# A change to a kernel

A Trainium2 kernel in raw Bass. Each change is traced through the code before it is run; then its result is given, and at the end why.

## The inputs

From the reference program:

~~~python
kernel_name = 'mk_flamingo_gated_d2_seqx_r4_8d3de0'
~~~

The reference program's inputs, by name, type and shape:

~~~text
x: float32 [16, 256, 256]
ctx_1024: float32 [16, 256, 256]
g_xattn: float32 [2]
g_ffn: float32 [2]
L0_xattn_Wq: float32 [256, 256]
L0_xattn_Wk: float32 [256, 256]
L0_xattn_Wv: float32 [256, 256]
L0_ffn_gate_w: float32 [32, 256]
L0_ffn_e_bias: float32 [32]
L0_ffn_up_w: float32 [32, 128, 256]
L0_ffn_down_w: float32 [32, 256, 128]
L0_ffn_shared_up_w: float32 [512, 256]
L0_ffn_shared_down_w: float32 [256, 512]
L1_xattn_wq: float32 [256, 256]
L1_xattn_bq: float32 [256]
L1_xattn_wk: float32 [256, 256]
L1_xattn_bk: float32 [256]
L1_xattn_wv: float32 [256, 256]
L1_xattn_bv: float32 [256]
L1_xattn_wo: float32 [256, 256]
L1_xattn_bo: float32 [256]
L1_ffn_W_fc: float32 [1024, 256]
L1_ffn_W_proj: float32 [256, 1024]
~~~

## The kernel

This version passes the check below. Parts that the changes do not touch are left out, as marked.

~~~python
from contextlib import ExitStack
import numpy as np
import concourse.bass as bass
from concourse import mybir
F32 = mybir.dt.float32
F16 = mybir.dt.float16
ALU = mybir.AluOpType
ACT = mybir.ActivationFunctionType
AX_X = mybir.AxisListType.X
P = 128
NB, SEQ, D = 16, 256, 256
DT = D // P
PAIR = 2
T = PAIR * SEQ
TT = T // P
GROUPS = NB // PAIR
EXPERTS, SHARED = 32, 4
CHUNKS = EXPERTS + SHARED
FC = 8
TOP_GROUPS, TOP_K = 4, 6
EXPERT_GROUPS = 8
ROUTED_SCALE = 2.5
HEADS, HD = 16, 16
STEPS, BETA, THRESHOLD = 5, 0.9, 1.0
EPS = 1e-5
SX = 16.0
SW = 256.0
SR = 8.0
SV = 16.0
SM = 16.0
SF = 1.0 / 16.0
BIG = 1.0e30
WEIGHTS = {}
def pack(part, sizes):
    at = 0
    for name, n in sizes:
        WEIGHTS[name] = (part, at, n)
        at += n
    return at
STAGES = 3
_cols = (pack(0, (("wq0", DT * D), ("wk0", DT * D), ("wv0", DT * D), ("gate", DT * EXPERTS),
# ... lines 42 to 50 stand in the diff
                  ("decay", 2 * SEQ), ("den", P), ("pick", EXPERTS)):
    CONSTS[_name] = (CCOLS, _n)
    CCOLS += _n
HEAD = 4
class Signal:
    def __init__(self, sem, events):
        self.sem = sem
        self.events = list(events)
    def at(self, g, event):
        return HEAD + g * len(self.events) + self.events.index(event) + 1
def wait(eng, sem, value):
    if not isinstance(value, int) or value > 0:
        eng.wait_ge(sem, value)
class Banks:
    def __init__(self, banks, full, read, steps):
        self.banks, self.full, self.read, self.steps = banks, full, read, list(steps)
    def bank(self, step):
        return self.banks[self.steps.index(step) % len(self.banks)]
    def reader(self, step):
        return self.read[self.steps.index(step) % len(self.banks)]
    def full_at(self, g, step):
        return g * len(self.steps) + self.steps.index(step) + 1
    def read_at(self, g, step, done=1):
        k, n = self.steps.index(step), len(self.banks)
        return HEAD + g * len(range(k % n, len(self.steps), n)) + k // n + done
    def wait_free(self, eng, g, step):
        wait(eng, self.reader(step), self.read_at(g, step, 0))
    def wait_full(self, eng, g, step):
        eng.wait_ge(self.full, self.full_at(g, step))
    def wait_read(self, eng, g, step):
        eng.wait_ge(self.reader(step), self.read_at(g, step))
def constants():
    c = np.zeros((P, CCOLS), np.float32)
# ... lines 84 to 89 left out
    scale = scale_vec[None, :] ** (pos / np.float32(512.0))[:, None]
    freqs = np.float32(1.0) / np.float32(10000.0) ** (np.arange(half, dtype=np.float32) / np.float32(half))
    angle = pos[:, None] * freqs[None, :]
    undo = np.float32(SR / (SX * SW))
    put("cq", (np.cos(angle) * scale * undo).T)
    put("sq", (np.sin(angle) * scale * undo).T)
    put("ck", (np.cos(angle) * (1.0 / scale) * undo).T)
    put("sk", (np.sin(angle) * (1.0 / scale) * undo).T)
# ... lines 98 to 107 left out
    return c
def build(nc, x, ctx, gates, weights0, weights1, consts, ebias, bqk, bv, bo, x_mid, den_mid, out):
    with ExitStack() as whole:
        sem = lambda name: whole.enter_context(nc.semaphore(name))
        psum = [whole.enter_context(nc.psum_tensor(f"bank{b}", [P, 512], F32)) for b in range(8)]
        def sb(name, shape, dt=F32, to=whole):
            return to.enter_context(nc.sbuf_tensor(name, shape, dt))
        w1_hi, w1_lo = (sb(f"w1_{n}", [P, WCOLS[1]], F16) for n in ("hi", "lo"))
        table = sb("table", [P, CCOLS])
        pick16 = sb("pick16", [P, EXPERTS], F16)
        minus_half = sb("minus_half", [P, TT])
        gate_in = sb("gate_in", [P, 4])
        tanh_g = sb("tanh_g", [P, 4])
        step_of = sb("step_of", [P, 4])
        bias_e = sb("bias_e", [P, EXPERTS])
        bias_qk = sb("bias_qk", [P, 4])
        bias_v = sb("bias_v", [P, D])
        bias_o = sb("bias_o", [P, D])
        def const(name):
            o, n = CONSTS[name]
            return table[:, o:o + n]
        ident = const("ident")
        layer0 = whole.enter_context(ExitStack())
        w0_hi, w0_lo = (sb(f"w0_{n}", [P, WCOLS[0]], F16, layer0) for n in ("hi", "lo"))
        w_hi, w_lo = (w0_hi, w1_hi), (w0_lo, w1_lo)
        def weight(part, name, start, n):
            layer, at, _ = WEIGHTS[name]
            return part[layer][:, at + start:at + start + n]
        loaded = [sem(f"weights_loaded{i}") for i in range(STAGES)]
        consts_in = sem("consts_in")
        tanh_done = sem("tanh_done")
        setup_done = sem("setup_done")
# ... lines 140 to 148 stand in the diff
                               (bias_e[:, :], ebias.partition_broadcast(P)),
                               (bias_v[:, :], bv.partition_broadcast(P)),
                               (bias_o[:, :], bo.partition_broadcast(P)),
# ... lines 152 to 177 stand in the diff
                dve.wait_ge(consts_in, 6 * 16)
                nc.vector.tensor_copy(pick16[:, :], const("pick")).then_inc(setup_done, 1)
                dve.wait_ge(tanh_done, 1)
# ... lines 181 to 195 stand in the diff
            todo = [ab for a_hi, a_lo, b_hi, b_lo in pairs for ab in parts3(a_hi, a_lo, b_hi, b_lo)]
            for n, (a, b) in enumerate(todo):
                mm = pe.matmul(dst, a, b, start=n == 0, stop=n == len(todo) - 1)
            return mm
        def run(main, *sides):
            never = 1000
            slots = [next(side, never) for side in sides]
            def until(now):
                for n, side in enumerate(sides):
                    while slots[n] <= now:
                        slots[n] = next(side, never)
            for now, _ in enumerate(main):
                until(now)
            until(never - 1)
        def transposes(pe, bank, src, dt):
            for tt in range(TT):
                mm = pe.transpose(bank[:, tt * P:(tt + 1) * P], src[:, tt, dt * P:(dt + 1) * P], ident)
            return mm
        with ExitStack() as first:
            x_tok = [sb(f"x_tok{p}", [P, TT, D], to=first) for p in range(2)]
            ctx_tok = sb("ctx_tok", [P, TT, D], to=first)
            xn = sb("xn", [P, TT, D], to=first)
            stats = sb("stats", [P, TT, 6], to=first)
            moments = sb("moments", [P, TT, 2], to=first)
            var_eps = sb("var_eps", [P, TT], to=first)
            rstd = sb("rstd", [P, TT], to=first)
            xt_hi, xt_lo = (sb(f"xt_{n}", [P, DT, T], F16, first) for n in ("hi", "lo"))
            ct_hi, ct_lo = (sb(f"ct_{n}", [P, DT, T], F16, first) for n in ("hi", "lo"))
            rot = {s: sb(f"rot_{s}", [P, 4, T], to=first) for s in "qk"}
            rot_hi = {s: sb(f"rot_hi_{s}", [P, 2, T], F16, first) for s in "qk"}
            rot_lo = {s: sb(f"rot_lo_{s}", [P, 2, T], F16, first) for s in "qk"}
            v_hi, v_lo = (sb(f"v_{n}", [P, TT, D], F16, first) for n in ("hi", "lo"))
            sc_f = rot["q"][:, 2:4, :].rearrange("p b (k q) -> p b k q", k=2)
# ... lines 229 to 234 left out
            pair_hi = sb("pair_hi", [P, TT * EXPERT_GROUPS, 2], to=first)
            pair_lo = sb("pair_lo", [P, TT * EXPERT_GROUPS, 2], to=first)
            best = sb("best", [P, 3, TT * EXPERT_GROUPS], to=first)
            g_pad = sb("g_pad", [P, TT, 12], to=first)
            g_out = sb("g_out", [P, TT, 12], to=first)
            top8 = sb("top8", [P, TT, 8], to=first)
            g_mask = sb("g_mask", [P, TT, EXPERT_GROUPS], to=first)
            e_pad = sb("e_pad", [P, TT, EXPERTS + 2], to=first)
            e_out = sb("e_out", [P, TT, EXPERTS + 2], to=first)
            chosen = sb("chosen", [P, TT, EXPERTS], to=first)
            total = sb("total", [P, TT], to=first)
            combine = sb("combine", [P, TT, EXPERTS], to=first)
            comb_t = [sb(f"comb_t{p}", [96, T], F16, first) for p in range(2)]
            relu = sb("relu", [P, 2, T], to=first)
            gated = sb("gated", [P, 2, T], to=first)
            hid = sb("hid", [P, 3, T], to=first)
            hid_hi, hid_lo = (sb(f"hid_{n}", [P, 3, T], F16, first) for n in ("hi", "lo"))
            acc, hbank, cbank = psum[0:2], psum[2:4], psum[4]
            STEP0 = ["ctx0", "ctx1", "k0", "k1", "v0", "v1", "x0", "x1", "q0", "q1", "s0", "s1", "o0", "o1",
                     "f0", "f1", "logits", "logits_t", "comb_t"]
            FILL = {"ctx0": 0, "ctx1": 0, "k0": 2, "k1": 3, "v0": 4, "v1": 5, "x0": 7, "x1": 7, "q0": 9, "q1": 10,
                    "s0": 14, "s1": 15, "o0": 18, "o1": 19, "f0": 23, "f1": 23, "logits": 25, "logits_t": 27,
                    "comb_t": 35}
            ring = Banks(psum[5:8], sem("a_bank_full"), [sem(f"a_bank_read{b}") for b in range(3)], STEP0)
            x_in = [sem(f"a_x_in{p}") for p in range(2)]
            x_out = [sem(f"a_x_out{p}") for p in range(2)]
            ctx_in = sem("a_ctx_in")
            norm = Signal(sem("a_norm"), [f"{n}{k}" for k in range(2) for n in ("var", "xn")])
            rsqrt = Signal(sem("a_rsqrt"), ["0", "1"])
            hi_done = Signal(sem("a_hi_done"), ["ctx0", "ctx1", "v0", "k", "v1", "x0", "x1", "q", "s0", "s1",
                                                "f0", "f1", "comb"])
            lo_done = Signal(sem("a_lo_done"), ["k", "q", "s0", "s1"])
            turned = Signal(sem("a_turned"), ["k", "q"])
# ... lines 268 to 273 stand in the diff
            gated_done = Signal(sem("a_gated_done"), range(EXPERTS))
            hid_done = Signal(sem("a_hid_done"), range(CHUNKS))
            hid_hi_done = Signal(sem("a_hid_hi_done"), range(CHUNKS))
            hid_lo_done = Signal(sem("a_hid_lo_done"), range(CHUNKS))
            down_done = Signal(sem("a_down_done"), range(CHUNKS))
            x_done = Signal(sem("a_x_done"), [0, 1])
            def previous(sig, g, k):
                return HEAD + g * len(sig.events) + k + 1
            block = first.enter_context(nc.Block())
            def attend_sp(sp, i, j):
                p = j
                wait(sp, x_out[p], 16 * i)
                sp.dma_start(x_tok[p][:, :, :], x[2 * i + j]).then_inc(x_in[p], 16)
                g = 2 * i + j
                if not isinstance(g, int) or g > 0:
                    ring.wait_full(sp, g - 1, "ctx1")
                sp.dma_start(ctx_tok[:, :, :], ctx[2 * i + j]).then_inc(ctx_in, 16)
            def attend_pe(pe, i, j):
                p, g = j, 2 * i + j
                def fill(step):
                    ring.wait_free(pe, g, step)
                    return ring.bank(step)
                def project(s, a_hi, a_lo, src):
                    for m in range(2):
                        yield FILL[f"{s}{m}"]
                        b = fill(f"{s}{m}")
                        for dt in range(DT):
                            ring.wait_read(pe, g, f"{src}{dt}")
                        product(pe, b[:, :], [(weight(w_hi, f"w{s}0", dt * D + m * P, P),
                                               weight(w_lo, f"w{s}0", dt * D + m * P, P),
                                               a_hi[:, dt, :], a_lo[:, dt, :]) for dt in range(DT)]) \
                            .then_inc(ring.full, 1)
                yield FILL["ctx0"]
# ... lines 307 to 310 left out
                for n in range(2):
                    yield FILL[f"v{n}"]
                    b = fill(f"v{n}")
                    for half in range(2):
                        tt = 2 * n + half
                        mm = product(pe, b[:, half * D:(half + 1) * D],
                                     [(ct_hi[:, dt, tt * P:(tt + 1) * P], ct_lo[:, dt, tt * P:(tt + 1) * P],
                                       weight(w_hi, "wv0", dt * D, D), weight(w_lo, "wv0", dt * D, D))
# ... lines 319 to 325 left out
                for b in range(PAIR):
                    yield FILL[f"s{b}"]
                    bank = fill(f"s{b}")
                    pe.wait_ge(lo_done.sem, lo_done.at(g, "q"))
# ... lines 330 to 336 left out
                for b in range(PAIR):
# ... lines 338 to 340 left out
                    pe.wait_ge(lo_done.sem, lo_done.at(g, f"s{b}"))
# ... lines 342 to 354 left out
                product(pe, bank[0:EXPERTS, :], [(weight(w_hi, "gate", dt * EXPERTS, EXPERTS),
                                                  weight(w_lo, "gate", dt * EXPERTS, EXPERTS),
# ... lines 357 to 372 left out
            def attend_act(act, i, j):
                p, g = j, 2 * i + j
                def high(step, hi, scale):
                    yield FILL[step]
                    ring.wait_full(act, g, step)
                    nc.scalar.activation(hi, ring.bank(step)[:, :], ACT.Copy, scale=scale).then_inc(hi_done.sem, 1)
                def high_turned(s):
                    act.wait_ge(turned.sem, turned.at(g, s))
                    nc.scalar.activation(rot_hi[s][:, :, :], rot[s][:, 0:2, :], ACT.Copy).then_inc(hi_done.sem, 1)
                for dt in range(DT):
                    yield from high(f"ctx{dt}", ct_hi[:, dt, :], SX)
                yield from high("v0", v_hi[:, 0:2, :], SV / (SX * SW))
                yield FILL["k1"] + 2
                high_turned("k")
                yield from high("v1", v_hi[:, 2:4, :], SV / (SX * SW))
# ... lines 388 to 391 left out
                for b in range(PAIR):
                    yield FILL[f"s{b}"] + 1
                    ring.wait_read(act, g, f"s{b}")
                    nc.scalar.activation(sc_hi[:, b, :, :], sc_f[:, b, :, :], ACT.Copy).then_inc(hi_done.sem, 1)
# ... lines 396 to 403 left out
                nc.scalar.activation(comb_t[p][0:EXPERTS, :], ring.bank("comb_t")[0:EXPERTS, :], ACT.Copy) \
                  .then_inc(hi_done.sem, 1)
            def moments_of(dve, sig, src):
                for tt in range(TT):
                    nc.vector.bn_stats(stats[:, tt, :], src[:, tt, :])
# ... lines 409 to 413 left out
            def normalise(dve, sig, k, rs, g, src):
                dve.wait_ge(rs.sem, rs.at(g, f"{k}"))
                for tt in range(TT):
                    ins = nc.vector.tensor_scalar(xn[:, tt, :], src[:, tt, :], moments[:, tt, 0:1], rstd[:, tt:tt + 1],
                                                  ALU.subtract, ALU.mult)
                ins.then_inc(sig.sem, 1)
            def low_of_bank(dve, rg, sig, g, step, key, hi, lo, scale, cols=slice(None), rows=slice(None)):
                dve.wait_ge(sig.sem, sig.at(g, key))
                nc.vector.scalar_tensor_tensor(out=lo, in0=rg.bank(step)[rows, cols], scalar=scale, in1=hi,
                                               op0=ALU.mult, op1=ALU.subtract).then_inc(rg.reader(step), 1)
            def attend_dve(dve, i, j):
                p, g = j, 2 * i + j
                def low(step, hi, lo, scale):
                    yield FILL[step]
                    low_of_bank(dve, ring, hi_done, g, step, step, hi, lo, scale)
                def turn(s):
                    cos = const(f"c{s}").unsqueeze(1).to_broadcast([P, PAIR, SEQ])
                    sin = const(f"s{s}").unsqueeze(1).to_broadcast([P, PAIR, SEQ])
                    for m, (fa, fb) in enumerate(((cos, sin), (sin, cos))):
                        yield FILL[f"{s}{m}"]
                        ring.wait_full(dve, g, f"{s}{m}")
                        src = ring.bank(f"{s}{m}")[:, :].rearrange("p (b t) -> p b t", b=PAIR)
                        for n, f in enumerate((fa, fb)):
                            ins = nc.vector.tensor_tensor(
                                rot[s][:, 2 * m + n, :].rearrange("p (b t) -> p b t", b=PAIR), src, f, ALU.mult)
                        ins.then_inc(ring.reader(f"{s}{m}"), 1)
                def values(n):
                    yield from low(f"v{n}", v_hi[:, 2 * n:2 * n + 2, :].rearrange("p t d -> p (t d)"),
                                   v_lo[:, 2 * n:2 * n + 2, :].rearrange("p t d -> p (t d)"), SV / (SX * SW))
# ... lines 443 to 458 left out
                for b in range(PAIR):
                    yield FILL[f"s{b}"]
                    ring.wait_full(dve, g, f"s{b}")
                    nc.vector.tensor_tensor(sc_f[:, b, :, :].rearrange("p k q -> p (k q)"), ring.bank(f"s{b}")[:, :],
                                            const("decay"), ALU.mult).then_inc(ring.reader(f"s{b}"), 1)
                for b in range(PAIR):
                    yield FILL[f"s{b}"] + 2
                    dve.wait_ge(hi_done.sem, hi_done.at(g, f"s{b}"))
                    nc.vector.tensor_tensor(sc_lo[:, b, :, :], sc_f[:, b, :, :], sc_hi[:, b, :, :], ALU.subtract) \
                      .then_inc(lo_done.sem, 1)
                for b in range(PAIR):
# ... lines 470 to 472 left out
                    nc.vector.scalar_tensor_tensor(out=xs, in0=ring.bank(f"o{b}")[:, :], scalar=step_of[:, 0:1], in1=xs,
                                                   op0=ALU.mult, op1=ALU.add).then_inc(ring.reader(f"o{b}"), 1)
# ... lines 475 to 484 left out
                nc.vector.tensor_scalar(logit_t[:, :], ring.bank("logits")[0:EXPERTS, :], -1 / (SX * SW), 88.0,
                                        ALU.mult, ALU.min).then_inc(ring.reader("logits"), 1)
                for n, _ in enumerate(router(dve, g)):
# ... lines 488 to 491 left out
            def low_of_turned(dve, g, s):
                dve.wait_ge(hi_done.sem, hi_done.at(g, s))
                nc.vector.tensor_tensor(rot_lo[s][:, :, :], rot[s][:, 0:2, :], rot_hi[s][:, :, :], ALU.subtract) \
                  .then_inc(lo_done.sem, 1)
            def router(dve, g):
# ... lines 497 to 524 left out
                for tt in range(TT):
                    ins = V.tensor_tensor(e_pad[:, tt, 0:EXPERTS].rearrange("p (g f) -> p g f", f=4),
                                          biased[:, tt, :].rearrange("p (g f) -> p g f", f=4),
                                          g_mask[:, tt, :].unsqueeze(2).to_broadcast([P, EXPERT_GROUPS, 4]), ALU.mult)
# ... lines 529 to 537 left out
                done(V.scalar_tensor_tensor(out=chosen[:, :, :], in0=e_out[:, :, 0:EXPERTS], scalar=-BIG,
                                            in1=score[:, :, :], op0=ALU.is_equal, op1=ALU.mult))
# ... lines 540 to 542 left out
                V.scalar_tensor_tensor(out=combine[:, :, :], in0=chosen[:, :, :], scalar=ROUTED_SCALE,
                                            in1=total[:, :].unsqueeze(2).to_broadcast([P, TT, EXPERTS]),
                                            op0=ALU.mult, op1=ALU.mult).then_inc(combined.sem, 1)
            def attend_pool(pool, i, j):
# ... lines 547 to 551 left out
                def turn(s):
                    for m in range(2):
                        ring.wait_read(pool, g, f"{s}{m}")
                    nc.gpsimd.tensor_tensor(rot[s][:, 0, :], rot[s][:, 0, :], rot[s][:, 2, :], ALU.subtract)
                    nc.gpsimd.tensor_tensor(rot[s][:, 1, :], rot[s][:, 1, :], rot[s][:, 3, :], ALU.add) \
# ... lines 557 to 565 left out
            def experts_pe(pe, i, j):
                p, g = j, 2 * i + j
                def up(e):
                    wait(pe, relu_done.sem, previous(relu_done, g, e - 2))
                    product(pe, hbank[e % 2][:, :],
                            [(weight(w_hi, "up", (e * DT + dt) * P, P), weight(w_lo, "up", (e * DT + dt) * P, P),
                              xf_hi[p][:, dt, :], xf_lo[p][:, dt, :]) for dt in range(DT)]).then_inc(up_done.sem, 1)
                def spread(e):
                    wait(pe, gated_done.sem, previous(gated_done, g, e - 1))
                    pe.matmul(cbank[:, :], pick16[0:96, e:e + 1].to_broadcast([96, P]), comb_t[p][:, :],
                              start=True, stop=True).then_inc(cb_done.sem, 1)
                def down(e):
                    pe.wait_ge(hid_lo_done.sem, hid_lo_done.at(g, e))
                    if e == 0:
                        wait(pe, x_done.sem, previous(x_done, g, -1))
                    for tt in range(TT):
                        hi, lo = (h[:, e % 3, tt * P:(tt + 1) * P] for h in (hid_hi, hid_lo))
                        for n, (a, b) in enumerate(parts3(hi, lo, weight(w_hi, "down", e * D, D),
                                                          weight(w_lo, "down", e * D, D))):
# ... lines 585 to 600 left out
            def experts_act(act, i, j):
                g = 2 * i + j
                for e in range(CHUNKS + 1):
                    if e < CHUNKS:
                        act.wait_ge(up_done.sem, up_done.at(g, e))
                        wait(act, hid_done.sem, previous(hid_done, g, e - 2))
                        nc.scalar.activation(relu[:, e % 2, :], hbank[e % 2][:, :], ACT.Relu, scale=1 / (SX * SW)) \
                          .then_inc(relu_done.sem, 1)
                    if e >= 1:
                        act.wait_ge(hid_done.sem, hid_done.at(g, e - 1))
                        wait(act, down_done.sem, previous(down_done, g, e - 4))
                        nc.scalar.activation(hid_hi[:, (e - 1) % 3, :], hid[:, (e - 1) % 3, :], ACT.Copy) \
                          .then_inc(hid_hi_done.sem, 1)
                    yield
            def experts_dve(dve, i, j):
                p, g = j, 2 * i + j
                for e in range(CHUNKS + 1):
                    if e < EXPERTS:
                        dve.wait_ge(relu_done.sem, relu_done.at(g, e))
                        dve.wait_ge(cb_done.sem, cb_done.at(g, e))
                        wait(dve, hid_done.sem, previous(hid_done, g, e - 2))
                        nc.vector.tensor_tensor(gated[:, e % 2, :], relu[:, e % 2, :], cbank[:, :], ALU.mult) \
                          .then_inc(gated_done.sem, 1)
                    if e >= 1:
                        dve.wait_ge(hid_hi_done.sem, hid_hi_done.at(g, e - 1))
                        nc.vector.tensor_tensor(hid_lo[:, (e - 1) % 3, :], hid[:, (e - 1) % 3, :],
                                                hid_hi[:, (e - 1) % 3, :], ALU.subtract).then_inc(hid_lo_done.sem, 1)
                    yield
                dve.wait_ge(down_done.sem, down_done.at(g, CHUNKS - 1))
                for n in range(2):
                    xs = x_tok[p][:, 2 * n:2 * n + 2, :].rearrange("p t d -> p (t d)")
                    nc.vector.scalar_tensor_tensor(out=xs, in0=acc[n][:, :], scalar=step_of[:, 1:2], in1=xs,
                                                   op0=ALU.mult, op1=ALU.add).then_inc(x_done.sem, 1)
                yield
            def experts_pool(pool, i, j):
                g = 2 * i + j
                for e in range(CHUNKS):
                    if e < EXPERTS:
                        pool.wait_ge(gated_done.sem, gated_done.at(g, e))
                    else:
                        pool.wait_ge(relu_done.sem, relu_done.at(g, e))
                    wait(pool, hid_lo_done.sem, previous(hid_lo_done, g, e - 3))
                    by = gated if e < EXPERTS else relu
                    nc.gpsimd.tensor_tensor(hid[:, e % 3, :], relu[:, e % 2, :], by[:, e % 2, :], ALU.mult) \
                      .then_inc(hid_done.sem, 1)
                    yield
            def experts_sp(sp, i, j):
# ... lines 648 to 654 stand in the diff
                    for j in range(2):
# ... lines 656 to 662 stand in the diff
                attend_sp(sp, 0, 1)
                with sp.Fori(0, GROUPS // 2 - 1) as i:
# ... lines 665 to 672 stand in the diff
            def _(pe):
                pe.wait_ge(preset, 1)
# ... lines 675 to 681 stand in the diff
                    nc.vector.memset(comb_t[p][64:96, :], 0.0)
# ... lines 683 to 689 stand in the diff
                          hid_done, hid_hi_done, hid_lo_done, down_done, x_done):
                    pool.sem_inc(s.sem, HEAD)
                for s in ring.read:
                    pool.sem_inc(s, HEAD)
                both(pool, attend_pool, experts_pool)
        layer0.close()
        with ExitStack() as second:
            x_tok = sb("x1_tok", [P, TT, D], to=second)
            x_res = [sb(f"x1_res{p}", [P, TT, D], to=second) for p in range(2)]
            ctx_tok = sb("ctx1_tok", [P, TT, D], to=second)
            xn = sb("xn1", [P, TT, D], to=second)
            stats = sb("stats1", [P, TT, 6], to=second)
            moments = sb("moments1", [P, TT, 2], to=second)
            var_eps = sb("var_eps1", [P, TT], to=second)
            rstd = sb("rstd1", [P, TT], to=second)
            xt_hi, xt_lo = (sb(f"xt1_{n}", [P, DT, T], F16, second) for n in ("hi", "lo"))
            ct_hi, ct_lo = (sb(f"ct1_{n}", [P, DT, T], F16, second) for n in ("hi", "lo"))
            qk = sb("qk", [P, 2, T], to=second)
            qk_hi, qk_lo = ([sb(f"qk_{n}{p}", [P, 4, T], F16, second) for p in range(2)] for n in ("hi", "lo"))
            v_one = [sb(f"v_one{p}", [P, TT, HEADS, 2 * HD], to=second) for p in range(2)]
            q_stack, k_stack = ([sb(f"{n}_stack{b}", [P, HEADS, SEQ], F16, second) for b in range(PAIR)] for n in "qk")
            row_max = sb("row_max", [P, 2, HEADS], to=second)
            max_hi, max_lo = (sb(f"max_{n}", [HEADS, SEQ], F16, second) for n in ("hi", "lo"))
            NPR = 4
            prob = sb("prob", [P, NPR, 2, SEQ], to=second)
            mixed = sb("mixed", [P, 2, 2 * SEQ], to=second)
            den = sb("den_rows", [P, 4 * 4 * SEQ // P], to=second)
            den_inv = sb("den_inv", [P, 4 * 4 * SEQ // P], to=second)
            inverse = sb("inverse", [P, 2, 2 * SEQ], to=second)
            att = sb("att", [P, 2, 2 * SEQ], to=second)
            att_hi, att_lo = (sb(f"att_{n}", [P, 4, SEQ], F16, second) for n in ("hi", "lo"))
            proj = sb("proj", [P, 2, D], to=second)
            xf_hi, xf_lo = (sb(f"xf1_{n}", [P, DT, T], F16, second) for n in ("hi", "lo"))
# ... lines 723 to 731 left out
            MAX = tuple(b * ROW for b in range(PAIR))
            TURN = tuple(b * ROW + HEADS for b in range(PAIR))
# ... lines 734 to 740 left out
            MIXED = tuple((b + 2) * ROW for b in range(PAIR))
# ... lines 742 to 787 left out
            def exists(g, first=0):
                return not isinstance(g, int) or first <= g < GROUPS
            def groups(eng, front_of, attention_of, tail_of):
                def beside(g, p):
                    sides = [tail_of(eng, g - turn, (p + turn) % 2, turn)
                             for turn in range(TAIL_TURNS, 0, -1) if exists(g - turn)]
                    if exists(g + 1):
                        sides.append(front_of(eng, g + 1, 1 - p))
                    run(attention_of(eng, g, p), *sides)
                run(iter(()), front_of(eng, 0, 0))
                for g in range(TAIL_TURNS):
                    beside(g, g % 2)
                with eng.Fori(0, (GROUPS - 1 - TAIL_TURNS) // 2) as i:
                    for k in range(TAIL_TURNS, TAIL_TURNS + 2):
                        beside(i * 2 + k, k % 2)
                for g in range(GROUPS - 1, GROUPS + TAIL_TURNS):
# ... lines 804 to 832 left out
            def _(sp):
# ... lines 834 to 860 left out
                with sp.Fori(0, (GROUPS - 1 - TAIL_TURNS) // 2) as i:
                    for k in range(TAIL_TURNS, TAIL_TURNS + 2):
                        beside(i * 2 + k, k % 2)
                for g in range(GROUPS - 1, GROUPS + 3):
                    beside(g, g % 2)
                sp.wait_ge(x_out, HEAD + 16 * GROUPS)
            def front_pe(pe, g, p):
# ... lines 868 to 875 left out
                def project(s, a_hi, a_lo, src):
                    for m in range(2):
                        yield FRONT[f"{s}{m}"]
                        b = fill(f"{s}{m}")
                        front.wait_read(pe, g, f"{src}1")
                        product(pe, b[:, :], [(weight(w_hi, f"w{s}1", dt * D + m * P, P),
                                               weight(w_lo, f"w{s}1", dt * D + m * P, P),
# ... lines 883 to 890 left out
                for n in range(2):
                    yield FRONT[f"v{n}"]
                    b = fill(f"v{n}")
                    for half in range(2):
                        tt = 2 * n + half
                        mm = product(pe, b[:, half * D:(half + 1) * D],
                                     [(ct_hi[:, dt, tt * P:(tt + 1) * P], ct_lo[:, dt, tt * P:(tt + 1) * P],
                                       weight(w_hi, "wv1", dt * D, D), weight(w_lo, "wv1", dt * D, D))
                                      for dt in range(DT)])
                    mm.then_inc(front.full, 1)
            def attention_pe(pe, g, p):
# ... lines 902 to 938 left out
                for s in range(SLOTS):
                    b, h = divmod(s, ROW)
                    before = (g, p, 0) if b == 1 else (g - 1, 1 - p, 1)
                    if exists(before[0]) and h in heads:
                        scores(before[0], before[2], h)
                    if exists(before[0]) and h - MIX_LAG in heads:
                        mix(*before, h - MIX_LAG)
# ... lines 946 to 950 left out
            def project_out(pe, g, b):
                tail.wait_free(pe, g, f"wo{b}")
                pe.wait_ge(att_low.sem, att_low.at(g, b))
                for qt in range(2):
                    mm = product(pe, tail.bank(f"wo{b}")[:, qt * D:(qt + 1) * D],
                                 [(att_hi[:, n, qt * P:(qt + 1) * P], att_lo[:, n, qt * P:(qt + 1) * P],
                                   weight(w_hi, "wo", n * D, D), weight(w_lo, "wo", n * D, D)) for n in range(4)])
                mm.then_inc(tail.full, 1)
            def tail_pe(pe, g, p, turn):
# ... lines 960 to 964 left out
                def up(f):
                    tail.wait_free(pe, g, f"up{f}")
                    product(pe, tail.bank(f"up{f}")[:, :],
                            [(weight(w_hi, "fc", (f * DT + dt) * P, P), weight(w_lo, "fc", (f * DT + dt) * P, P),
                              xf_hi[:, dt, :], xf_lo[:, dt, :]) for dt in range(DT)]).then_inc(tail.full, 1)
                def down(f):
# ... lines 971 to 973 left out
                    for tt in range(TT):
                        hi, lo = (h[:, f % 2, tt * P:(tt + 1) * P] for h in (hid_hi, hid_lo))
                        for n, (a, b) in enumerate(parts3(hi, lo, weight(w_hi, "proj", f * D, D),
                                                          weight(w_lo, "proj", f * D, D))):
# ... lines 978 to 986 left out
            def _(pe):
                pe.wait_ge(preset, 1 + PAIR)
                groups(pe, front_pe, attention_pe, tail_pe)
            def front_act(act, g, p):
                def high(step, hi):
                    yield FRONT[step]
                    front.wait_full(act, g, step)
                    nc.scalar.activation(hi, front.bank(step)[:, :], ACT.Copy, scale=SX).then_inc(front_hi.sem, 1)
                def biased(first, s, n):
                    for m in range(2):
                        yield FRONT[f"{s}{m}"]
                        front.wait_full(act, g, f"{s}{m}")
                        nc.scalar.activation(qk[:, m, :], front.bank(f"{s}{m}")[:, :], ACT.Identity,
                                             bias=bias_qk[:, n + m:n + m + 1], scale=1 / (SX * SW)) \
                          .then_inc(front.reader(f"{s}{m}"), 1)
                        front.wait_read(act, g, f"{s}{m}")
                        if s == "k":
                            for st in stacked:
                                wait(act, st, (g - 1) * STACKED)
                        nc.scalar.activation(qk_hi[p][:, first + m, :], qk[:, m, :], ACT.Copy).then_inc(front_hi.sem, 1)
# ... lines 1007 to 1012 left out
            def attention_act(act, g, p):
                def evacuate(g, b, n):
                    act.wait_ge(mixing.sem, mixing.at(g, f"{b}head{8 * n + 7}"))
                    act.wait_ge(att_done.sem, att_done.at(g, b) - 1)
                    nc.scalar.activation(mixed[:, n, :], ubank[:, :], ACT.Copy).then_inc(mix_read.sem, 1)
                for s in range(SLOTS):
                    b, h = divmod(s, ROW)
                    gb, bb = (g, 0) if b == 1 else (g - 1, 1)
                    if exists(gb):
# ... lines 1022 to 1024 left out
                        if h in heads:
                            seconds.wait_full(act, gb, f"{bb}exp{h}")
                            act.wait_ge(mixing.sem, mixing.at(gb, f"{bb}head{h}") - NPR)
                            nc.scalar.activation(prob[:, h % NPR, :, :], seconds.bank(f"{bb}exp{h}")[:, :],
                                                 ACT.Exp, scale=float(HD) ** -0.5) \
                              .then_inc(seconds.reader(f"{bb}exp{h}"), 1)
                    if exists(g) and h == HEADS:
                        firsts.wait_full(act, g, f"{b}turn")
                        wait(act, max_stacked, (g * PAIR + b) * 32)
                        nc.scalar.activation(max_hi[:, :], firsts.bank(f"{b}turn")[0:HEADS, 0:SEQ], ACT.Copy,
                                             scale=-1 / SM).then_inc(max_high.sem, 1)
                    yield
            def tail_act(act, g, p, turn):
                def high_att(b):
                    act.wait_ge(att_done.sem, att_done.at(g, b))
                    nc.scalar.activation(att_hi[:, :, :], att[:, :, :], ACT.Copy).then_inc(att_high.sem, 1)
                def high_f(dt):
                    tail.wait_full(act, g, f"f{dt}")
                    nc.scalar.activation(xf_hi[:, dt, :], tail.bank(f"f{dt}")[:, :], ACT.Copy, scale=SX) \
                      .then_inc(tail_hi.sem, 1)
                def rectify(f):
                    tail.wait_full(act, g, f"up{f}")
                    act.wait_ge(hid_done.sem, hid_done.at(g, f) - 2)
                    nc.scalar.activation(relu[:, f % 2, :], tail.bank(f"up{f}")[:, :], ACT.Relu,
                                         scale=SF ** 0.5 / (SX * SW)).then_inc(tail.reader(f"up{f}"), 1)
                def high(f):
                    act.wait_ge(hid_done.sem, hid_done.at(g, f))
                    act.wait_ge(down_done.sem, down_done.at(g, f) - 2)
                    nc.scalar.activation(hid_hi[:, f % 2, :], hid[:, f % 2, :], ACT.Copy).then_inc(hid_hi_done.sem, 1)
                def drive_out():
                    act.wait_ge(down_done.sem, down_done.at(g, FC - 1))
                    act.wait_ge(fired.sem, fired.at(g, 0) - 1)
                    for n in range(2):
                        nc.scalar.activation(drive[:, n * 2 * D:(n + 1) * 2 * D], acc[n][:, :], ACT.Copy,
                                             scale=1 / (SW * SF)).then_inc(driven.sem, 1)
# ... lines 1060 to 1063 left out
                def load_x():
                    wait(act, x_out, HEAD + 16 * (g - 1))
# ... lines 1066 to 1077 left out
            def _(act):
                groups(act, front_act, attention_act, tail_act)
            V = nc.vector
            def front_dve(dve, g, p):
# ... lines 1082 to 1084 left out
                def low_qk(first, s):
                    for m in range(2):
                        yield FRONT[f"{s}{m}"] + 1
                        dve.wait_ge(front_hi.sem, front_hi.at(g, f"{s}{m}"))
                        V.tensor_tensor(qk_lo[p][:, first + m, :], qk[:, m, :], qk_hi[p][:, first + m, :], ALU.subtract) \
# ... lines 1090 to 1101 left out
                for n in range(2):
                    yield FRONT[f"v{n}"] + 1
                    front.wait_full(dve, g, f"v{n}")
                    if n == 0:
                        wait(dve, mixing.sem, mixing.at(g - 2, f"1head{HEADS - 1}"))
                    for half in range(2):
                        ins = V.scalar_tensor_tensor(
                            out=v_one[p][:, 2 * n + half, :, 0:HD],
                            in0=front.bank(f"v{n}")[:, half * D:(half + 1) * D].rearrange("p (h d) -> p h d", h=HEADS),
                            scalar=1 / (SX * SW), in1=bias_v[:, :].rearrange("p (h d) -> p h d", h=HEADS),
                            op0=ALU.mult, op1=ALU.add).then_inc(values.sem, 1)
                    dve.wait_ge(values.sem, values.at(g, 2 * n + 1))
                    dve.sem_inc(front.reader(f"v{n}"), 1)
            def attention_dve(dve, g, p):
                for s in range(SLOTS):
# ... lines 1117 to 1121 left out
                    if exists(g) and h == HEADS:
                        low_of_bank(dve, firsts, max_high, g, f"{b}turn", f"{b}max", max_hi[:, :], max_lo[:, :],
                                    -1 / SM, cols=slice(0, SEQ), rows=slice(0, HEADS))
                    yield
            def tail_dve(dve, g, p, turn):
# ... lines 1127 to 1130 left out
                def divide(b):
                    dve.wait_ge(inverse_in, 64 * (g * PAIR + b + 1))
                    dve.wait_ge(att_low.sem, att_low.at(g, b) - 1)
                    V.tensor_tensor(att[:, :, :], mixed[:, :, :], inverse[:, :, :], ALU.mult).then_inc(att_done.sem, 1)
                def low_att(b):
                    dve.wait_ge(att_high.sem, att_high.at(g, b))
                    V.tensor_tensor(att_lo[:, :, :].rearrange("p n q -> p (n q)"), att[:, :, :].rearrange("p n q -> p (n q)"),
                                    att_hi[:, :, :].rearrange("p n q -> p (n q)"), ALU.subtract).then_inc(att_low.sem, 1)
                def add_attention(b):
                    tail.wait_full(dve, g, f"wo{b}")
                    V.scalar_tensor_tensor(out=proj[:, :, :], in0=tail.bank(f"wo{b}")[:, :].rearrange("p (q d) -> p q d", q=2),
                                           scalar=1 / SW, in1=bias_o[:, :].unsqueeze(1).to_broadcast([P, 2, D]),
                                           op0=ALU.mult, op1=ALU.add).then_inc(tail.reader(f"wo{b}"), 1)
# ... lines 1144 to 1147 left out
                    V.scalar_tensor_tensor(out=rows, in0=proj[:, :, :], scalar=step_of[:, 2:3], in1=rows,
                                           op0=ALU.mult, op1=ALU.add).then_inc(x_mixed.sem, 1)
# ... lines 1150 to 1154 left out
                def low_hid(f):
                    dve.wait_ge(hid_hi_done.sem, hid_hi_done.at(g, f))
                    V.tensor_tensor(hid_lo[:, f % 2, :], hid[:, f % 2, :], hid_hi[:, f % 2, :], ALU.subtract) \
                     .then_inc(hid_lo_done.sem, 1)
                def integrate(k, c):
# ... lines 1160 to 1163 left out
                    cols = slice(c * 2 * D, (c + 1) * 2 * D)
                    before = drive if k == 2 else mem[(k - 1) % 2]
                    V.scalar_tensor_tensor(out=leak[:, cols], in0=before[:, cols], scalar=BETA, in1=drive[:, cols],
                                           op0=ALU.mult, op1=ALU.add)
# ... lines 1168 to 1170 left out
                    V.scalar_tensor_tensor(out=mem[k % 2][:, cols], in0=before[:, cols], scalar=THRESHOLD,
                                           in1=leak[:, cols], op0=ALU.is_gt, op1=ALU.subtract, reverse1=True) \
                     .then_inc(potential.sem, 1)
                def add_spikes():
                    dve.wait_ge(counted.sem, counted.at(g, (STEPS, 1)))
                    V.scalar_tensor_tensor(out=xs, in0=spikes[:, :], scalar=step_of[:, 3:4], in1=xs,
                                           op0=ALU.mult, op1=ALU.add).then_inc(fired.sem, 1)
# ... lines 1178 to 1187 left out
            def _(dve):
# ... lines 1189 to 1203 left out
            def tail_pool(pool, g, p, turn):
                def count(k, c):
                    cols = slice(c * 2 * D, (c + 1) * 2 * D)
                    if k == 1:
# ... lines 1208 to 1211 left out
                        nc.gpsimd.tensor_scalar(spikes[:, cols], drive[:, cols], THRESHOLD, None, ALU.is_gt) \
                          .then_inc(counted.sem, 1)
                    else:
# ... lines 1215 to 1218 left out
                        nc.gpsimd.tensor_scalar(spike[:, cols], mem[k % 2][:, cols], THRESHOLD, None, ALU.is_gt) \
                          .then_inc(over.sem, 1)
                        pool.wait_ge(over.sem, over.at(g, (k, c)))
                        nc.gpsimd.tensor_tensor(spikes[:, cols], spikes[:, cols], spike[:, cols], ALU.add) \
# ... lines 1223 to 1227 left out
            def _(pool):
# ... lines 1229 to 1234 left out
                groups(pool, front_pool, lambda pool, g, p: iter(range(SLOTS)), tail_pool)
def kernel(**inputs):
# ... lines 1237 to 1239 left out
    def tokens(v):
        return np.ascontiguousarray(v.reshape(GROUPS, TT, P, D).transpose(0, 2, 1, 3))
    def rows(w, cols=None):
        w = w if cols is None else w[:, cols]
# ... lines 1244 to 1261 left out
    for ws, n in zip(packed, WCOLS):
        ws.append(np.zeros((P, n - sum(w.shape[1] for w in ws)), np.float32))
    bqk = np.stack([a[n][by_place].reshape(2, P) for n in ("L1_xattn_bq", "L1_xattn_bk")]).reshape(4, P).T
    arrays = {
        "x": tokens(a["x"]), "ctx": tokens(a["ctx_1024"]),
        "gates": np.stack([a["g_xattn"], a["g_ffn"]], axis=1).reshape(4),
        "weights0": np.concatenate(packed[0], axis=1), "weights1": np.concatenate(packed[1], axis=1),
# ... lines 1269 to 1274 left out
    x_mid = nc.dram_tensor("x_mid", (GROUPS, P, TT, D), F32, kind="Internal").ap()
    out = nc.dram_tensor("out_x", (GROUPS, P, TT, D), F32, kind="ExternalOutput").ap()
# ... lines 1277 to 1280 left out
    return got.reshape(GROUPS, P, TT, D).transpose(0, 2, 1, 3).reshape(NB, SEQ, D)
~~~

## The check

Each version is built for the chip and then run in the instruction-level simulator with its race detector on. The run must end, and the outputs must be finite and agree with the reference within bounds. A version can fail by a data race, a semaphore race, a deadlock, NaN or inf, wrong values, a read of memory that it has not written, or a refusal by the build. The simulator fills memory that was never written with NaN and refuses most reads of bytes that still belong to an earlier tile. The race detector takes semaphore waits and drains, with what follows from them, as order. Queue order serves between TensorE's matmuls and transposes, except in the row-tile case below; on another engine it does not order a compute instruction's write after an earlier compute instruction's read, whatever the distance. It also counts as data races, when nothing orders them, two engines on one PSUM bank and 32-partition quadrant, reads included; two matmuls from different row tiles of one tiling mode into one bank and quadrant; and two Pool instructions in which different Q7 cores both read or both write the same 16 partitions, the cores being counted from each operand's start partition. A wait on an engine's compute instruction covers its earlier compute instructions. Most reads of SBUF or PSUM bytes last written under another tensor's name are refused, padding included.

## Change 1, to the kernel above

~~~diff
--- before.py
+++ after.py
@@ -42,9 +42,10 @@
                   ("up", CHUNKS * DT * P), ("down", CHUNKS * D))),
          pack(1, (("wq1", DT * D), ("wk1", DT * D), ("wv1", DT * D), ("wo", 4 * D),
                   ("fc", FC * DT * P), ("proj", FC * D))))
-ROUNDS = (7, 2)
-STAGE = tuple(-(-c // (r * STAGES)) for c, r in zip(_cols, ROUNDS))
-WCOLS = tuple(n * r * STAGES for n, r in zip(STAGE, ROUNDS))
+ROUNDS = 7
+PIECES1 = 6
+STAGE = (-(-_cols[0] // (ROUNDS * STAGES)), -(-_cols[1] // PIECES1))
+WCOLS = (STAGE[0] * ROUNDS * STAGES, STAGE[1] * PIECES1)
 CONSTS = {}
 CCOLS = 0
 for _name, _n in (("ident", P), ("cq", SEQ), ("sq", SEQ), ("ck", SEQ), ("sk", SEQ),
@@ -140,9 +141,9 @@
         rounded = sem("weights_rounded")
         split = sem("weights_split")
         with ExitStack() as first:
-            stage = sb("stage", [P, STAGES, max(STAGE)], to=first)
+            stage = sb("stage", [P, STAGES, STAGE[0]], to=first)
             block = first.enter_context(nc.Block())
-            packs = ((0, weights0, 0, ROUNDS[0]), (1, weights1, ROUNDS[0], ROUNDS[1]))
+            n = STAGE[0]
             @block.sync
             def _(sp):
                 for t, src in ((table[:, :], consts), (bias_qk[:, :], bqk),
@@ -152,26 +153,21 @@
                                (gate_in[:, :], gates.partition_broadcast(P))):
                     sp.dma_start(t, src).then_inc(consts_in, 16)
                 for s in range(STAGES):
-                    sp.dma_start(stage[:, s, 0:STAGE[0]], weights0[:, s * STAGE[0]:(s + 1) * STAGE[0]]) \
-                      .then_inc(loaded[s], 16)
-                for k, src, before, rounds in packs:
-                    n = STAGE[k]
-                    with sp.Fori(1 if k == 0 else 0, rounds) as i:
-                        for s in range(STAGES):
-                            sp.wait_ge(split, (i + before) * STAGES + s - STAGES + 1)
-                            sp.dma_start(stage[:, s, 0:n], src[:, bass.ds(i * (STAGES * n) + s * n, n)]) \
-                              .then_inc(loaded[s], 16)
+                    sp.dma_start(stage[:, s, :], weights0[:, s * n:(s + 1) * n]).then_inc(loaded[s], 16)
+                with sp.Fori(1, ROUNDS) as i:
+                    for s in range(STAGES):
+                        sp.wait_ge(split, i * STAGES + s - STAGES + 1)
+                        sp.dma_start(stage[:, s, :], weights0[:, bass.ds(i * (STAGES * n) + s * n, n)]) \
+                          .then_inc(loaded[s], 16)
             @block.scalar
             def _(act):
                 act.wait_ge(consts_in, 6 * 16)
                 nc.scalar.activation(tanh_g[:, :], gate_in[:, :], ACT.Tanh).then_inc(tanh_done, 1)
-                for k, _, before, rounds in packs:
-                    n = STAGE[k]
-                    with act.Fori(0, rounds) as i:
-                        for s in range(STAGES):
-                            act.wait_ge(loaded[s], (i + before) * 16 + 16)
-                            nc.scalar.activation(w_hi[k][:, bass.ds(i * (STAGES * n) + s * n, n)], stage[:, s, 0:n],
-                                                 ACT.Copy, scale=SW).then_inc(rounded, 1)
+                with act.Fori(0, ROUNDS) as i:
+                    for s in range(STAGES):
+                        act.wait_ge(loaded[s], i * 16 + 16)
+                        nc.scalar.activation(w0_hi[:, bass.ds(i * (STAGES * n) + s * n, n)], stage[:, s, :],
+                                             ACT.Copy, scale=SW).then_inc(rounded, 1)
             @block.vector
             def _(dve):
                 nc.vector.memset(minus_half[:, :], -0.5).then_inc(setup_done, 1)
@@ -181,15 +177,13 @@
                 for k, undo in enumerate((1 / SV, 1 / SW, 1.0, 1 / STEPS)):
                     nc.vector.tensor_scalar(step_of[:, k:k + 1], tanh_g[:, k:k + 1], undo, None, ALU.mult) \
                       .then_inc(setup_done, 1)
-                for k, _, before, rounds in packs:
-                    n = STAGE[k]
-                    with dve.Fori(0, rounds) as i:
-                        for s in range(STAGES):
-                            dve.wait_ge(rounded, (i + before) * STAGES + s + 1)
-                            cols = bass.ds(i * (STAGES * n) + s * n, n)
-                            nc.vector.scalar_tensor_tensor(out=w_lo[k][:, cols], in0=stage[:, s, 0:n], scalar=SW,
-                                                           in1=w_hi[k][:, cols], op0=ALU.mult, op1=ALU.subtract) \
-                              .then_inc(split, 1)
+                with dve.Fori(0, ROUNDS) as i:
+                    for s in range(STAGES):
+                        dve.wait_ge(rounded, i * STAGES + s + 1)
+                        cols = bass.ds(i * (STAGES * n) + s * n, n)
+                        nc.vector.scalar_tensor_tensor(out=w0_lo[:, cols], in0=stage[:, s, :], scalar=SW,
+                                                       in1=w0_hi[:, cols], op0=ALU.mult, op1=ALU.subtract) \
+                          .then_inc(split, 1)
         def parts3(a_hi, a_lo, b_hi, b_lo):
             return ((a_hi, b_hi), (a_hi, b_lo), (a_lo, b_hi))
         def product(pe, dst, pairs):
@@ -268,6 +262,9 @@
             combined = Signal(sem("a_combined"), [0])
             preset = sem("a_preset")
             waited = sem("a_waited")
+            stage1 = [rot[s][:, :, :].rearrange("p m t -> p (m t)")[:, 0:STAGE[1]] for s in "qk"]
+            loaded1 = [sem(f"a_weights1_loaded{n}") for n in range(2)]
+            rounded1, split1 = sem("a_weights1_rounded"), sem("a_weights1_split")
             up_done = Signal(sem("a_up_done"), range(CHUNKS))
             relu_done = Signal(sem("a_relu_done"), range(CHUNKS))
             cb_done = Signal(sem("a_cb_done"), range(EXPERTS))
@@ -648,7 +645,28 @@
                 g = 2 * i + j
                 sp.wait_ge(x_done.sem, x_done.at(g, 1))
                 sp.dma_start(x_mid[g], x_tok[j][:, :, :]).then_inc(x_out[j], 16)
-            def both(eng, attend, experts):
+            def weights1_sp(sp):
+                n = STAGE[1]
+                sp.wait_ge(lo_done.sem, lo_done.at(GROUPS - 1, "q"))
+                for i in range(PIECES1):
+                    wait(sp, split1, i - 1)
+                    sp.dma_start(stage1[i % 2], weights1[:, i * n:(i + 1) * n]).then_inc(loaded1[i % 2], 16)
+            def weights1_act(act):
+                n = STAGE[1]
+                for i in range(PIECES1):
+                    yield 3 + 5 * i
+                    act.wait_ge(loaded1[i % 2], i // 2 * 16 + 16)
+                    nc.scalar.activation(w1_hi[:, i * n:(i + 1) * n], stage1[i % 2], ACT.Copy, scale=SW) \
+                      .then_inc(rounded1, 1)
+            def weights1_dve(dve):
+                n = STAGE[1]
+                for i in range(PIECES1):
+                    yield 4 + 5 * i
+                    dve.wait_ge(rounded1, i + 1)
+                    nc.vector.scalar_tensor_tensor(out=w1_lo[:, i * n:(i + 1) * n], in0=stage1[i % 2], scalar=SW,
+                                                   in1=w1_hi[:, i * n:(i + 1) * n], op0=ALU.mult, op1=ALU.subtract) \
+                      .then_inc(split1, 1)
+            def both(eng, attend, experts, beside_last=lambda eng: iter(())):
                 for _ in attend(eng, 0, 0):
                     pass
                 with eng.Fori(0, GROUPS // 2 - 1) as i:
@@ -656,7 +674,7 @@
                         run(experts(eng, i, j), attend(eng, i + j, 1 - j))
                 last = GROUPS // 2 - 1
                 run(experts(eng, last, 0), attend(eng, last, 1))
-                run(experts(eng, last, 1), iter(()))
+                run(experts(eng, last, 1), beside_last(eng))
             @block.sync
             def _(sp):
                 attend_sp(sp, 0, 0)
@@ -665,8 +683,9 @@
                     for j in range(2):
                         experts_sp(sp, i, j)
                         attend_sp(sp, i + 1, j)
-                for j in range(2):
-                    experts_sp(sp, GROUPS // 2 - 1, j)
+                experts_sp(sp, GROUPS // 2 - 1, 0)
+                weights1_sp(sp)
+                experts_sp(sp, GROUPS // 2 - 1, 1)
                 for j in range(2):
                     sp.wait_ge(x_out[j], 16 * (GROUPS // 2))
             @block.tensor
@@ -675,7 +694,7 @@
                 both(pe, attend_pe, experts_pe)
             @block.scalar
             def _(act):
-                both(act, attend_act, experts_act)
+                both(act, attend_act, experts_act, weights1_act)
             @block.vector
             def _(dve):
                 for p in range(2):
@@ -683,7 +702,7 @@
                 nc.vector.memset(g_pad[:, :, EXPERT_GROUPS:], BIG)
                 nc.vector.memset(e_pad[:, :, EXPERTS:], BIG).then_inc(preset, 1)
                 dve.wait_ge(preset, 1)
-                both(dve, attend_dve, experts_dve)
+                both(dve, attend_dve, experts_dve, weights1_dve)
             @block.gpsimd
             def _(pool):
                 for s in (norm, rsqrt, hi_done, lo_done, turned, combined, up_done, relu_done, cb_done, gated_done,
~~~

### Trace

1. The hunks, in order.
   - Constants: `ROUNDS` becomes 7, `PIECES1` = 6 is new, and `STAGE` and `WCOLS` are reformed.
   - Setup: `stage` is `[P, STAGES, STAGE[0]]`; `packs` goes and `n = STAGE[0]` comes. The SP, ACT and DVE loops cover `weights0` only (`loaded`, `rounded`, `split`).
   - Attention scope: `stage1` is two views of `rot["q"]` and `rot["k"]`; semaphores `loaded1[0..1]`, `rounded1` and `split1` are new.
   - New `weights1_sp`, `weights1_act` and `weights1_dve`; `both` takes `beside_last`.
   - SP places `weights1_sp` between the two last `experts_sp`; ACT and DVE pass their generators.

2. Sizes. Part 0 is 3·512 + 64 + 9216 + 9216 = 20032 columns; 20032/21 rounds up to 954, so `WCOLS[0]` = 20034. Part 1 is 3·512 + 1024 + 2048 + 2048 = 6656; 6656/6 rounds up to 1110, so `WCOLS[1]` = 6660. Both equal the old widths. `rot[s]` flattens to 4·512 = 2048 F32 columns, so `[:, 0:1110]` is in bounds. `stage` shrinks from 1110 to 954 columns per slot, and `stage1` takes no space. The host pads to `WCOLS`, and the sixth piece ends at 6660 exactly.

3. Setup loops. SP preloads rounds for i=0. At i=1, s=0 it waits `split` ≥ 1, at i=3, s=1 it waits 8, and at i=6, s=2 it waits 18, which is the split of the same slot one round earlier. ACT waits `loaded[s]` ≥ 16, 64 and 112 at i = 0, 3 and 6; seven DMAs give each slot 112. DVE waits `rounded` from 1 to 21. Slices `stage[:, s, :]` are 954 wide, like the destinations. `n` is a variable of `build`, and the later `for n` loops shown sit in nested functions or comprehensions, so it keeps 954 in the block. The removed pack-1 rounds carried only their own waits; nothing shown in the first block's bodies reads w1.

4. Does the first DMA into `stage1[0]` hit live data? The view covers columns 0..1109 of `rot["q"]`, while `sc_f = rot["q"][:, 2:4, :]` begins at column 1024. Columns 1024..1109 therefore belong to the scores too. The printed wait `lo_done.at(GROUPS - 1, "q")` is 4 + 28 + 2 = 34, whereas the scores finish at "s1", 36. This wait alone does not protect those 86 columns.

5. The wait before it in SP's program is in `experts_sp(sp, 3, 0)`: `sp.wait_ge(x_done.sem, x_done.at(g, 1))` with g = 6, value 4 + 12 + 2 = 18. DVE increments it after 37 yields of `experts_dve` for group 6, beside which `run` places `attend(7)`. The `sc_f` writes run at slots 14 and 15, and the `sc_lo` reads at 16 and 17. Main's 38th stretch, which adds `x_done`, is reached only after `until(36)`. Both writes and reads stand earlier on DVE, and the check says a wait on an engine's compute instruction covers its earlier compute instructions. ACT's reads of `sc_f` raise `hi_done` "s0" and "s1", which DVE awaits before `sc_lo`. So x_done = 18 covers every printed access to the overlap, and the short wait does no harm.

6. Other users of `rot`. Pool's in-place turn ends in `turned`. ACT awaits that before `rot_hi`, and DVE awaits `hi_done` before `rot_lo`, which raises `lo_done` "k" and then "q". DVE's own writes come before that. PE reads `rot_hi` and `rot_lo`, not `rot`. Group 7 is the last attention, so no later turn overwrites the staging. Lines 229 to 234 may hold more views; the printed lines show none. Router work at slots 27 to about 35 would also precede x_done(6), as far as the printed slots tell.

7. The stream by hand. SP i=0 and i=1 call `wait(sp, split1, -1)` and `0`, which emit nothing; both DMAs start in different buffers. i=2 waits `split1` ≥ 1, i=3 waits 2 and i=5 waits 4. ACT waits `loaded1[i % 2]` at 16, 16, 32, 32, 48, 48. DVE waits `rounded1` from 1 to 6.
   - Is buffer 0 free for i=2? `split1` = 1 is DVE's read of piece 0, itself after `rounded1` = 1, ACT's read, itself after the DMA landed. The old write and both reads are ordered.
   - Can two DMAs share one semaphore in flight? Piece 2 is issued only after ACT consumed 16 on `loaded1[0]`. The Trainium skill, "DMA: Bandwidth & Descriptors", warns that two DMAs in flight can fill each other's count; here at most one per semaphore is in flight.

8. Deadlock. ACT pieces sit after steps 3, 8, 13, 18, 23 and 28 of group 7's experts; DVE's after 4, 9, 14, 19, 24 and 29. ACT piece 0 needs only DMA 0, whose gate x_done(6) lies in the preceding `run` on DVE. ACT piece 2 at step 13 needs `split1` ≥ 1, from DVE after step 4. ACT piece 5 at 28 needs `split1` ≥ 4, from DVE after 19. DVE at step 4 needs ACT's relu 4, which follows only piece 0. Each edge points to earlier expert work. SP's x_done(7) wait comes after the six issues, and x_done(7) does not need SP once these have landed.

9. `run` with the new side: 37 main steps on ACT reach now = 36, so slots 3 to 28 all fire; on DVE 4 to 29 do too. PE and Pool get the default empty iterator. SP calls `weights1_sp` directly, and it is a plain function without `yield`, so its body does execute.

10. Semaphore soundness. `split1` and `rounded1` each have one engine incrementing. `lo_done` is raised by DVE after Pool's HEAD of 4. Pool's HEAD increments precede its turn work in program order, and DVE's "q" step follows that work through `turned` and `hi_done`, so the value 34 cannot come from an unordered mix.

11. Operands and values. ACT reads F32 SBUF and writes F16 `w1_hi` with scale SW; DVE computes SW·w − hi into `w1_lo`, the same arithmetic as before. Both read under the name `rot_q` or `rot_k`, which the DMA wrote in full width. All w1 writes are in this block; PE reads w1 only in the next block, and ACT and DVE issue them before leaving this one.

12. Forecast weighing. No fault survives. The riskiest access is DMA 0 into `rot["q"]` columns 1024..1109 against `sc_f` of group 7; it is closed by `sp.wait_ge(x_done.sem, x_done.at(g, 1))` for g = 6. A residual risk lies in the unseen views of lines 229 to 234. The version is expected to pass.

Verdict before the run: it passes the check (chance of passing: 88 in 100).

### Result

The version passed the check.

## Why change 1 passed

A near version was refused by the build:

~~~text
AssertionError: ran out of SBUF while allocating tensor stage1 (dt.float32[128, 2, 1110]); need 8880B, have 736B (base=228608, top=229344)
  line 1296, in kernel: build(nc, *aps, x_mid, den_mid, out)
  line 265, in build: stage1 = sb("stage1", [P, 2, STAGE[1]], to=first)
  line 115, in sb: return to.enter_context(nc.sbuf_tensor(name, shape, dt))
~~~

From that version to this one:

~~~diff
--- before.py
+++ after.py
@@ -263,5 +263,5 @@
             preset = sem("a_preset")
             waited = sem("a_waited")
-            stage1 = sb("stage1", [P, 2, STAGE[1]], to=first)
+            stage1 = [rot[s][:, :, :].rearrange("p m t -> p (m t)")[:, 0:STAGE[1]] for s in "qk"]
             loaded1 = [sem(f"a_weights1_loaded{n}") for n in range(2)]
             rounded1, split1 = sem("a_weights1_rounded"), sem("a_weights1_split")
@@ -648,7 +648,8 @@
             def weights1_sp(sp):
                 n = STAGE[1]
+                sp.wait_ge(lo_done.sem, lo_done.at(GROUPS - 1, "q"))
                 for i in range(PIECES1):
                     wait(sp, split1, i - 1)
-                    sp.dma_start(stage1[:, i % 2, :], weights1[:, i * n:(i + 1) * n]).then_inc(loaded1[i % 2], 16)
+                    sp.dma_start(stage1[i % 2], weights1[:, i * n:(i + 1) * n]).then_inc(loaded1[i % 2], 16)
             def weights1_act(act):
                 n = STAGE[1]
@@ -656,5 +657,5 @@
                     yield 3 + 5 * i
                     act.wait_ge(loaded1[i % 2], i // 2 * 16 + 16)
-                    nc.scalar.activation(w1_hi[:, i * n:(i + 1) * n], stage1[:, i % 2, :], ACT.Copy, scale=SW) \
+                    nc.scalar.activation(w1_hi[:, i * n:(i + 1) * n], stage1[i % 2], ACT.Copy, scale=SW) \
                       .then_inc(rounded1, 1)
             def weights1_dve(dve):
@@ -663,5 +664,5 @@
                     yield 4 + 5 * i
                     dve.wait_ge(rounded1, i + 1)
-                    nc.vector.scalar_tensor_tensor(out=w1_lo[:, i * n:(i + 1) * n], in0=stage1[:, i % 2, :], scalar=SW,
+                    nc.vector.scalar_tensor_tensor(out=w1_lo[:, i * n:(i + 1) * n], in0=stage1[i % 2], scalar=SW,
                                                    in1=w1_hi[:, i * n:(i + 1) * n], op0=ALU.mult, op1=ALU.subtract) \
                       .then_inc(split1, 1)
~~~

The staging needs 2 × 1110 × 4 = 8880 bytes per partition. The near version asked for it as a new tensor, and the build refused it: "need 8880B, have 736B". This version takes it from bytes already owned, `rot[s][:, :, :].rearrange("p m t -> p (m t)")[:, 0:STAGE[1]]`, so nothing is allocated.

Reuse creates the real risk: each view covers columns 0..1109, and `sc_f` starts at column 1024 of `rot["q"]`. The new wait, `lo_done.at(GROUPS - 1, "q")`, is 34, while "s1" is 36, so it does not cover those 86 columns.

The order comes from the place of `weights1_sp(sp)` after `experts_sp(sp, GROUPS // 2 - 1, 0)`. That call waits `x_done` ≥ 18. DVE raises it only after its slots 14 to 17 of group 7's attention, which write `sc_f` and compute `sc_lo`. ACT's reads of `sc_f` are awaited there through `hi_done`. The rule, from the check's description, is that a wait on an engine's compute instruction covers its earlier compute instructions.

By the printed lines that wait also covers the turns, so the `lo_done` wait looks redundant; a version without it was not run. Between pieces, `wait(sp, split1, i - 1)` holds each refill until DVE has read the buffer.

On a chip. No chip run of this version is shown, and a pass in the simulator leaves that open.

The trace in hindsight. The forecast was right. Steps 4 and 5 decide it: they find that 34 falls short of 36 and close the 86-column overlap with `x_done` ≥ 18. Recounted: widths 20034 and 6660, setup waits 1, 8 and 18, and expert slots 3 to 28 and 4 to 29 all hold. Step 2 says `stage1` takes no space, which is what the near version lacked. Step 6 rests partly on left-out lines, since the router's slots are not all printed; the pass settles for the simulator that no such access races. Step 3's remark on `n` and step 11's on the use of w1 also cover unprinted lines, and the pass agrees with both.

To carry over. When a DMA staging buffer becomes a view of an existing tensor, list every other view that overlaps its exact columns, and find the wait on the loading engine that follows the last access of each, counting waits made earlier in that engine's program.
